# A change to a kernel

A Trainium2 kernel in raw Bass. Each change is traced through the code before it is run; then its result is given, and at the end why.

## The inputs

From the reference program:

~~~python
kernel_name = 'mk_perceiver_d2_seqx_r8_900b1e'
~~~

The reference program's inputs, by name, type and shape:

~~~text
x: float32 [16, 32, 256]
ctx_2048: float32 [16, 512, 256]
mask_BxS2_ik0: int32 [16, 512]
L0_xattn_wq: float32 [256, 256]
L0_xattn_bq: float32 [256]
L0_xattn_wkv: float32 [512, 256]
L0_xattn_bkv: float32 [512]
L0_xattn_wp: float32 [256, 256]
L0_xattn_bp: float32 [256]
L0_attn_Wq: float32 [256, 2048]
L0_attn_Wk: float32 [256, 2048]
L0_attn_Wv: float32 [256, 2048]
L0_attn_Wo: float32 [2048, 256]
L0_attn_lambda_q1: float32 [64]
L0_attn_lambda_k1: float32 [64]
L0_attn_lambda_q2: float32 [64]
L0_attn_lambda_k2: float32 [64]
L0_attn_gn_weight: float32 [2048]
L0_attn_gn_bias: float32 [2048]
L0_ffn_w_gating: float32 [2, 256, 1024]
L0_ffn_w_linear: float32 [1024, 256]
L1_xattn_Wq: float32 [256, 256]
L1_xattn_bq: float32 [256]
L1_xattn_Wk: float32 [256, 256]
L1_xattn_bk: float32 [256]
L1_xattn_Wv: float32 [256, 256]
L1_xattn_bv: float32 [256]
L1_xattn_Wo: float32 [256, 256]
L1_xattn_bo: float32 [256]
L1_xattn_ln_gamma: float32 [256]
L1_xattn_ln_beta: float32 [256]
L1_xattn_residual_scale: float32 []
L1_attn_wq_down: float32 [256, 192]
L1_attn_q_norm_w: float32 [192]
L1_attn_wq_up: float32 [192, 2048]
L1_attn_wq_rope: float32 [192, 1024]
L1_attn_wkv_down: float32 [256, 64]
L1_attn_kv_norm_w: float32 [64]
L1_attn_wkv_up: float32 [64, 4096]
L1_attn_wk_rope: float32 [256, 64]
L1_attn_wo: float32 [2048, 256]
L1_ffn_w_fc: float32 [1024, 256]
L1_ffn_w_proj: float32 [256, 1024]
~~~

## The kernel

This version passes the check below. Parts that the changes do not touch are left out, as marked.

~~~python
import concourse.bass as bass
from concourse import mybir
from contextlib import ExitStack
F32 = mybir.dt.float32
BF16 = mybir.dt.bfloat16
FP8 = mybir.dt.float8e4
I32 = mybir.dt.int32
U32 = mybir.dt.uint32
U16 = mybir.dt.uint16
ALU = mybir.AluOpType
ACT = mybir.ActivationFunctionType
AX = mybir.AxisListType
P = 128
NB = 16
SQ = 32
D = 256
NC = D // P
ROWS = NB * SQ
NT = ROWS // P
BPT = P // SQ
KEYS = 512
KT = KEYS // P
H = 16
DH = D // H
# ... lines 25 to 33 left out
def wait(eng, sem, value):
    if isinstance(value, int) and value <= 0:
        return
    eng.wait_ge(sem, value)
class Chain:
    def __init__(self, eng, sem):
        self.eng, self.sem, self.n = eng, sem, 0
# ... lines 41 to 44 left out
    def mark(self, ins):
        self.n += 1
        ins.then_inc(self.sem, 1)
# ... lines 48 to 88 left out
        self.stats, self.y, self.at = 2 * NT * i, NT * i, sum(len(g) for g in GROUPS[:i])
        self.all = self.at + len(self.groups)
def norm_stats(nc, v, e, f, k, rows=None):
    ts = f.groups[k]
# ... lines 93 to 99 left out
    cols = slice(ts[0], ts[-1] + 1)
    nc.vector.tensor_scalar(e.ve[:, cols], e.mv[:, cols, 1], EPS, None, ALU.add).then_inc(e.s_var, 1)
def norm_power(nc, g, e, f, k):
    cols = slice(f.groups[k][0], f.groups[k][-1] + 1)
# ... lines 104 to 113 left out
def norm_turn(nc, pe, e, f, k, bank):
    ts = f.groups[k]
# ... lines 116 to 121 left out
def norm_cols(nc, act, e, f, k, bank, dst, scale=None, saturate=None):
    ts = f.groups[k]
# ... lines 124 to 151 left out
def xattn(nc, e, take, sem, L0, d):
    nm, me = ("x0", X0) if L0 else ("x1", X1)
    f = e.fronts[me]
    after = e.fronts[me + 1] if me + 1 < e.stages else None
# ... lines 156 to 158 left out
    s_qbd, s_scores, s_exp = sem(f"{nm}_qbd"), sem(f"{nm}_scores"), sem(f"{nm}_exp")
    s_mx = sem(f"{nm}_max" if L0 else f"{nm}_clipped")
    s_pv, s_o, s_rc, s_ones = sem(f"{nm}_pv"), sem(f"{nm}_o"), sem(f"{nm}_rc"), sem(f"{nm}_ones")
# ... lines 162 to 165 left out
    s_rows, s_res, s_xb = sem(f"{nm}_out_rows"), sem(f"{nm}_taken"), sem(f"{nm}_x_bias")
    if L0:
        s_pT, s_pT_act, s_pT_dve = sem("x0_pT"), sem("x0_pT_act"), sem("x0_pT_dve")
# ... lines 169 to 171 left out
    KVB = 5
    kT = [take([P, NC, KEYS], segment=0) for _ in range(KVB)]
    va = [take([P, KT, H, VW], segment=0) for _ in range(KVB)]
    if not L0:
        kT.append(take([P, NC, KEYS], segment=2))
# ... lines 177 to 190 left out
    if L0:
# ... lines 192 to 194 left out
        pT = [take([P, KT, P]) for _ in range(2)]
# ... lines 196 to 203 left out
    B = e.B
    U, S, T, O = (B[0], B[1]), (B[2], B[3], B[4], B[5]), (B[4], B[5]), (B[6], B[7])
# ... lines 206 to 215 left out
    def load_early(sp, n):
        cols = lambda a: a.rearrange("(c p) n -> p c n", p=P)
        for dst, src in ((wkv[:, :, 0:D], cols(d.wkT)), (wkv[:, :, D:2 * D], cols(d.wvT))):
# ... lines 219 to 223 left out
    def load_rest(sp):
        cols = lambda a: a.rearrange("(c p) n -> p c n", p=P)
# ... lines 226 to 233 left out
        for dst, src in loads:
# ... lines 235 to 244 left out
    def separate(g, b):
        wait(g, s_scores, 4 * (b - 1))
        for h in range(NC):
            cols = qT[:, h, b * SQ:(b + 1) * SQ]
# ... lines 249 to 283 left out
    def unit_pe(pe, u):
# ... lines 285 to 287 left out
        bank = U[i % 2]
# ... lines 289 to 316 left out
    def scores_cols(pe, b, kp):
# ... lines 318 to 322 left out
        for kk in range(2):
            for h in range(NC):
                for r in range(2):
                    k, a = 2 * kp + kk, slice(64 * r, 64 * r + 64)
                    ins = nc.tensor.matmul(S[2 * kp + r][:, (2 * kk + h) * P:(2 * kk + h + 1) * P],
# ... lines 328 to 436 left out
    def queries(pe):
# ... lines 438 to 504 left out
    def unit_act(act, u):
        b, i = u // 4, u % 4
        act.wait_ge(s_unit, u + 1)
        if i < 2:
            ins = nc.scalar.activation(kT[home(b)][:, i, :], U[i % 2], ACT.Identity, bias=bk[:, i:i + 1])
        else:
            ins = nc.scalar.activation(va[home(b)][:, 2 * i - 4:2 * i - 2, :, 0:DH],
                                       U[i % 2].rearrange("p (k h w) -> p k h w", k=2, h=H), ACT.Copy)
        ins.then_inc(s_ev[i % 2], 1)
    def unit_dve(v, u):
        b, i = u // 4, u % 4
        v.wait_ge(s_unit, u + 1)
        if i < 2:
            ins = nc.vector.tensor_scalar(kT[home(b)][:, i, :], U[i % 2], bk[:, i:i + 1], None, ALU.add)
        else:
            ins = nc.vector.tensor_copy(va[home(b)][:, 2 * i - 4:2 * i - 2, :, 0:DH],
# ... lines 521 to 526 left out
    def exp_cols(act, b, k):
# ... lines 528 to 530 left out
        nc.scalar.activation(pTk[b % 2][k], clip[k // 2][:, k % 2, :], ACT.Exp, bias=mb[:, b, k:k + 1],
                             scale=m01[:, b, k:k + 1]).then_inc(s_exp, 1)
# ... lines 533 to 631 left out
    def clip_cols(v, b, i):
# ... lines 633 to 635 left out
        dst = clip[kp].rearrange("p k (h r n) -> p (k h) r n", h=NC, r=2)[:, :, r, :]
# ... lines 637 to 737 left out
    def dve(v, done):
        if L0:
            for k in range(2):
                norm_stats(nc, v, e, f, k)
            for k in range(2):
                nc.vector.memset(O[k][:, 0:G * SQ], 0.0).then_inc(s_ones, 1)
# ... lines 744 to 752 left out
            nc.vector.tensor_copy(wqT.rearrange("p c n -> p (c n)"), B[2]).then_inc(s_wT_out, 1)
# ... lines 754 to 758 left out
        nc.vector.tensor_scalar(qT[:, 1, :], B[5], bq[:, 1:2], DH ** -0.5, ALU.add, ALU.mult).then_inc(s_qT_out, 1)
        if L0:
            v.wait_ge(s_wT, 2)
            nc.vector.tensor_copy(wpT.rearrange("p c n -> p (c n)"), B[3]).then_inc(s_wT_out, 1)
# ... lines 763 to 773 left out
        last = NT - 1
# ... lines 775 to 795 left out
DV = 2 * DA
LAMBDA_INIT = 0.8
PAIRS = H // 2
def attn(nc, e, take, sem, d):
    s_w = sem("a0_weights")
    f, after = e.fronts[A0], e.fronts[F0] if F0 < e.stages else None
    s_wv, s_small_in, s_w_in = sem("a0_wv_in"), sem("a0_small_in"), [sem(f"a0_wqk_in{i}") for i in range(2)]
    s_proj, s_qkv = sem("a0_proj"), sem("a0_qkv_act")
    s_scores = sem("a0_scores")
    s_sub, s_exp, s_soft, s_pr, s_pT = (sem(f"a0_{n}") for n in ("sub", "exp", "softmax", "probs", "pT"))
    s_pv, s_gn, s_var, s_rstd, s_norm = (sem(f"a0_{n}") for n in ("pv", "gn", "gn_var", "gn_rstd", "normed"))
    s_turn, s_oT, s_zero, s_lam, s_lamexp, s_centre, s_rows = (
        sem(f"a0_{n}") for n in ("turn", "oT", "zero", "lam_sums", "lam_exp", "centred", "out_rows"))
# ... lines 809 to 811 left out
    qT, kT = ([take([P, ROWS]) for _ in range(2)] for _ in range(2))
# ... lines 813 to 815 left out
    pT = [take([P, NT, P]) for _ in range(2)]
    gst, gve, grs = take([P, 2, 6]), take([P, NT]), [take([P, NT]) for _ in range(2)]
    nrm, oT = ([take([P, NT, DV]) for _ in range(2)] for _ in range(2))
    lv, lp, ls, le, nlam = take([P, 4, DA]), take([P, 2, DA]), take([P, 2]), take([P, 2]), take([P, 1])
    wmean = take([P, NC, 2])
    B = e.B
    PROJ, OB, TB, ACC = (B[0], B[1]), B[4], B[5], (B[6], B[7])
    SC = e.psum[:, 2:4, 0:NT * SQ].rearrange("p c (t k) -> p c t k", t=NT)
    N_W = 7
    gw_scale = 1.0 - LAMBDA_INIT
    def load_early(sp):
# ... lines 827 to 829 left out
        for dst, src in ((gw, d.L0_attn_gn_weight), (gb, d.L0_attn_gn_bias)):
            sp.dma_start(dst, src.rearrange("(h p) -> p h", p=P), allow_slow_non_contiguous=True).then_inc(s_small_in, 16)
    def load_pair(sp, p):
        if p >= 2:
            sp.wait_ge(s_proj, 6 * (p - 2) + 4)
        for dst, w in ((wq, d.L0_attn_Wq), (wk, d.L0_attn_Wk)):
            src = w.rearrange("(c p) (j f) -> p c j f", p=P, j=PAIRS)
            sp.dma_start(dst[p % 2], src[:, :, p, :]).then_inc(s_w_in[p % 2], 16)
    def load_out(sp):
        sp.dma_start(wo, d.L0_attn_Wo.rearrange("(h p) n -> p h n", p=P)).then_inc(s_w, 16)
    def centre_dve(v, p):
# ... lines 841 to 843 left out
        nc.vector.tensor_reduce(wmean, w, AX.X, ALU.add).then_inc(s_centre, 1)
# ... lines 845 to 847 left out
        for c in range(NC):
            ins = nc.vector.tensor_tensor(w[:, c], w[:, c], wmean[:, c, :].unsqueeze(2).to_broadcast([P, 2, DV]), ALU.subtract)
            if c == NC - 1:
                ins.then_inc(s_centre, 1)
    def small_dve(v):
        v.wait_ge(s_small_in, 16 * 6)
        e.ch.link(nc.vector.tensor_tensor(lp, lv[:, 0:2, :], lv[:, 2:4, :], ALU.mult))
        nc.vector.tensor_reduce(ls, lp, AX.X, ALU.add).then_inc(s_lam, 1)
# ... lines 856 to 861 left out
    def pool(g):
        for u in range(2):
            nc.gpsimd.memset(pT[u].rearrange("p t k -> p (t k)"), 0.0).then_inc(s_zero, 1)
# ... lines 865 to 884 left out
    def project(pe, g):
# ... lines 886 to 888 left out
        wait(pe, s_qkv, g - 1 if g >= EARLY + 2 else g - EARLY + 1)
        bank = PROJ[g % 2]
# ... lines 891 to 896 left out
        else:
            if g == 4:
                pe.wait_ge(s_centre, 3 * PAIRS)
# ... lines 900 to 904 left out
    def scores(pe, h):
        u = h % 2
        pe.wait_ge(s_qkv, 6 * (h // 2) + 2 * u + 2)
        wait(pe, s_sub, h)
# ... lines 909 to 915 left out
        last.then_inc(s_scores, 1)
    def values(pe, h):
        p, u = h // 2, h % 2
        pe.wait_ge(s_pT, 4 * h + 4)
        pe.wait_ge(s_qkv, 6 * p + 6)
        wait(pe, s_norm, h)
# ... lines 922 to 924 left out
        last.then_inc(s_pv, 1)
    def turn(pe, h):
        pe.wait_ge(s_norm, h + 1)
        wait(pe, s_oT, h)
# ... lines 929 to 931 left out
    def out_rows(pe, h):
        pe.wait_ge(s_oT, h + 1)
        for t in range(NT):
            ins = nc.tensor.matmul(ACC[t // 2][:, (t % 2) * D:(t % 2 + 1) * D], oT[h % 2][:, t, :], wo[:, h, :],
                                   start=(h == 0 and t % 2 == 0),
                                   stop=(h == H - 1 and t % 2 == 1))
            if t % 2:
                ins.then_inc(s_rows, 1)
    def units(*numbers):
        return numbers if X1 < e.stages else ()
    def pe(pe):
        pe.wait_ge(e.s_yT_out, f.all)
        for g in range(EARLY):
            project_part(pe, g, slice(HEAD, ROWS)).then_inc(s_proj, 1)
# ... lines 946 to 958 left out
        pe.wait_ge(s_qkv, 6 * PAIRS)
# ... lines 960 to 968 left out
    def copy_projected(act, g):
# ... lines 970 to 973 left out
        if j < 4:
            wait(act, s_scores, 2 * p + j // 2 - 1)
            dst = (qT, kT)[j % 2][j // 2]
        else:
            wait(act, s_pv, 2 * p - 2)
            dst = va[p % 2][:, 2 * j - 8:2 * j - 6, :].rearrange("p t f -> p (t f)")
        nc.scalar.activation(dst, home(g), ACT.Copy).then_inc(s_qkv, 1)
    def copy_oT(act, h):
        act.wait_ge(s_turn, h + 1)
        wait(act, s_rows, 2 * (h - 1))
        nc.scalar.activation(oT[h % 2].rearrange("p t r -> p (t r)"), TB, ACT.Identity,
                             bias=gb[:, h:h + 1], scale=gw[:, h:h + 1]).then_inc(s_oT, 1)
    def act(act):
# ... lines 987 to 989 left out
        for h in range(H):
            g = 3 * h + 2
            act.wait_ge(s_sub, h + 1)
            nc.scalar.activation(ex[h % 2], sc[h % 2], ACT.Exp, scale=DA ** -0.5).then_inc(s_exp, 1)
# ... lines 994 to 1007 left out
    def statistics(v, h):
        v.wait_ge(s_pv, h + 1)
# ... lines 1010 to 1013 left out
        wait(v, s_rstd, h)
        m2 = gst.rearrange("p a (t k) -> p (a t) k", t=2)[:, :, 2]
        nc.vector.tensor_scalar(gve, m2, 1.0 / DV, EPS, ALU.mult, ALU.add).then_inc(s_var, 1)
    def normalise(v, h):
        v.wait_ge(s_rstd, h + 1)
        wait(v, s_turn, h - 1)
        nc.vector.tensor_tensor(nrm[h % 2], OB.rearrange("p (t f) -> p t f", t=NT),
                                grs[h % 2].unsqueeze(2).to_broadcast([P, NT, DV]), ALU.mult).then_inc(s_norm, 1)
    def softmax_top(v, h):
        u = h % 2
        v.wait_ge(s_scores, h + 1)
        nc.vector.tensor_reduce(mx, SC, AX.X, ALU.max).then_inc(s_soft, 1)
        v.wait_ge(s_soft, 5 * h + 1)
        nc.vector.tensor_tensor(sc[u], SC, mx.unsqueeze(3).to_broadcast([P, 2, NT, SQ]), ALU.subtract).then_inc(s_sub, 1)
    over_keys = lambda x: x.rearrange("p c t -> p (c t)").unsqueeze(2).to_broadcast([P, 2 * NT, SQ])
    flat = lambda x: x.rearrange("p c t k -> p (c t) k")
    def softmax_rest(v, h):
        u = h % 2
        v.wait_ge(s_exp, h + 1)
        nc.vector.tensor_reduce(sm, ex[u], AX.X, ALU.add).then_inc(s_soft, 1)
        v.wait_ge(s_soft, 5 * h + 2)
        nc.vector.reciprocal(sm, sm).then_inc(s_soft, 1)
        v.wait_ge(s_soft, 5 * h + 3)
        nc.vector.tensor_scalar(sm[:, 1, :], sm[:, 1, :], nlam, None, ALU.mult).then_inc(s_soft, 1)
        v.wait_ge(s_soft, 5 * h + 4)
        nc.vector.tensor_tensor(flat(ex[u]), flat(ex[u]), over_keys(sm), ALU.mult).then_inc(s_soft, 1)
        v.wait_ge(s_soft, 5 * h + 5)
        nc.vector.tensor_tensor(pr, ex[u][:, 0, :, :], ex[u][:, 1, :, :], ALU.add).then_inc(s_pr, 1)
        v.wait_ge(s_pr, h + 1)
        wait(v, s_pv, h - 1)
        for k in range(BPT):
            a = 32 * k
            nc.vector.transpose(pT[u][a:a + 32, :, a:a + 32], pr[a:a + 32, :, :]).then_inc(s_pT, 1)
    def dve(v, done):
# ... lines 1048 to 1061 left out
        def residual(t):
            v.wait_ge(s_rows, 2 * (H - 1) + t // 2 + 1)
# ... lines 1064 to 1074 left out
HID = 1024
HT = HID // P
def ffn0(nc, e, take, sem, d):
    f, after = e.fronts[F0], e.fronts[X1] if X1 < e.stages else None
    s_w, s_w8, s_gate, s_up, s_gate_bf, s_gelu, s_up_bf, s_prod, s_act, s_rows = (
        sem(f"f0_{n}") for n in ("weights", "w8", "gate", "up", "gate_bf16", "gelu", "up_bf16", "product", "acts", "out_rows"))
    wg, wl = take([P, 2, NC, HID]), take([P, HT, D])
# ... lines 1082 to 1089 left out
    B = e.B
    TB, ACC = (B[4], B[5]), (B[6], B[7])
    def load(sp):
        sp.dma_start(wg, d.L0_ffn_w_gating.rearrange("g (c p) n -> p g c n", p=P)).then_inc(s_w, 16)
        sp.dma_start(wl, d.L0_ffn_w_linear.rearrange("(c p) n -> p c n", p=P)).then_inc(s_w, 16)
    flat = lambda a: a.rearrange("p g c n -> p (g c n)")
    def cast_act(act, k):
        if k == 4:
            act.wait_ge(s_w, 32)
        for n in {4 + i: (i,) for i in range(8)}.get(k, ()):
            part = slice(512 * n, 512 * n + 512)
            nc.scalar.activation(flat(wg8)[:, part], flat(wg)[:, part], ACT.Copy, saturate=False).then_inc(s_w8, 1)
        for n in {11: (0,), 12: (1,), 13: (2,), 14: (3,)}.get(k, ()):
            part = slice(2 * n, 2 * n + 2)
            nc.scalar.activation(wl8[:, part, :], wl[:, part, :], ACT.Copy, saturate=False).then_inc(s_w8, 1)
# ... lines 1105 to 1114 left out
    def gate_up(pe, h):
        if h >= HT:
            return
        for j, (signal, used) in enumerate(((s_gate, s_gate_bf), (s_up, s_up_bf))):
            wait(pe, used, h - 1)
            bank = B[2 + 2 * (h % 2) + j]
# ... lines 1121 to 1124 left out
    def out_rows(pe, h):
        pe.wait_ge(s_act, h + 1)
        for t in range(NT):
            ins = nc.tensor.matmul(ACC[t // 2][:, (t % 2) * D:(t % 2 + 1) * D], acts[:, h, t * P:(t + 1) * P], wl8[:, h, :],
                                   start=(h == 0 and t % 2 == 0), stop=(h == HT - 1 and t % 2 == 1))
            if t % 2:
                ins.then_inc(s_rows, 1)
# ... lines 1132 to 1151 left out
    def act(act):
# ... lines 1153 to 1156 left out
        for h in range(HT):
            act.wait_ge(s_gate, h + 1)
            nc.scalar.activation(gb[h % 2], B[2 + 2 * (h % 2)], ACT.Copy).then_inc(s_gate_bf, 1)
            act.wait_ge(s_up, h + 1)
            wait(act, s_prod, h - 1)
            nc.scalar.activation(ub[h % 2], B[3 + 2 * (h % 2)], ACT.Copy).then_inc(s_up_bf, 1)
# ... lines 1163 to 1168 left out
    def dve(v, done):
# ... lines 1170 to 1176 left out
        for k in range(2):
            v.wait_ge(s_rows, 2 * (HT - 1) + k + 1)
# ... lines 1179 to 1186 left out
def ffn1(nc, e, take, sem, d):
    f = e.fronts[F1]
    s_w, s_m, s_all, s_h, s_relu, s_y8, s_scale, s_top, s_z, s_h8, s_rows, s_final = (
        sem(f"f1_{n}") for n in ("weights", "max", "all_max", "hidden", "relu", "y8", "scale", "hidden_max",
# ... lines 1191 to 1196 left out
    wmx, mx, amax, scale, inv, both = (take([P, 4], segment=0) for _ in range(6))
# ... lines 1198 to 1206 left out
    B = e.B
    TOP, ACC = (B[2], B[0]), (B[6], B[7])
# ... lines 1209 to 1241 left out
    def top_pe(pe, i):
        pe.wait_ge(s_m, 2 + i)
        nc.tensor.transpose(TOP[i][:, 0:P], spread, e.ident).then_inc(s_all, 1)
    def pe(pe):
# ... lines 1246 to 1252 left out
        for h in range(HT):
            wait(pe, s_relu, h - 3)
            wait(pe, s_top, h - 3)
# ... lines 1256 to 1261 left out
        for h in range(HT + 1):
            for part, i, first, final in ((high8, h, h == 0, False), (low8, h - 1, False, h == HT)):
# ... lines 1264 to 1266 left out
                for t in range(NT):
                    ins = nc.tensor.matmul(ACC[t // 2][:, (t % 2) * D:(t % 2 + 1) * D], part[:, i, t * P:(t + 1) * P], wp8[:, i, :],
                                           start=(first and t % 2 == 0), stop=(final and t % 2 == 1))
                    if final and t % 2:
                        ins.then_inc(s_rows, 1)
    def act(act):
        for k in range(2):
            act.wait_ge(e.s_y, f.y + 2 * k + 2)
            nc.scalar.activation(flat(e.X[:, 2 * k:2 * k + 2, :]), ACC[k], ACT.Copy).then_inc(s_kept, 1)
# ... lines 1276 to 1278 left out
        for h in range(HT):
            act.wait_ge(s_h, h + 1)
            act.wait_ge(s_top, h + 1)
            nc.scalar.activation(hid[:, h, :], B[2 + h % 4], ACT.Relu, scale=both[:, 0:1]).then_inc(s_relu, 1)
        act.wait_ge(s_scale, 2)
        for h in range(HT):
            wait(act, s_h8, 2 * h - 3)
            nc.scalar.activation(z[h % 3], hid[:, h, :], ACT.Square, scale=both[:, 2:3]).then_inc(s_z, 1)
    def all_max(v, i):
        nc.vector.tensor_copy(spread, mx[:, i:i + 1].to_broadcast([P, P])).then_inc(s_m, 1)
# ... lines 1289 to 1291 left out
    def round_rows(v):
        parts = []
        for k in range(2):
            cols = slice(k * 2 * P, (k + 1) * 2 * P)
            parts.append((z1[:, :, cols], step[:, k], y8[:, :, cols]))
        for k, (x, st, _) in enumerate(parts):
            v.wait_ge(e.s_yT_out, f.at + k + 1)
# ... lines 1299 to 1310 left out
    def dve(v, done):
# ... lines 1312 to 1323 left out
        for h in range(HT):
            v.wait_ge(s_h, h + 1)
            nc.vector.tensor_reduce(hmx[:, h:h + 1], B[2 + h % 4], AX.X, ALU.max).then_inc(s_top, 1)
# ... lines 1327 to 1336 left out
        e.ch.mark(nc.vector.scalar_tensor_tensor(out=both[:, 1:2], in0=scale[:, H_:H_ + 1], scalar=2.0,
                                                 in1=scale[:, P_:P_ + 1], op0=ALU.mult, op1=ALU.mult))
        for h in range(HT + 1):
            if h < HT:
# ... lines 1341 to 1343 left out
                wait(v, s_h8, 2 * h - 3)
                e.ch.mark(nc.vector.tensor_scalar(low[u], z[u], HALF_MIN, HALF_SHIFT, ALU.min, ALU.add))
# ... lines 1346 to 1349 left out
        for t in range(NT):
            v.wait_ge(s_rows, t // 2 + 1)
            v.wait_ge(s_kept, 2)
            nc.vector.scalar_tensor_tensor(out=e.X[:, t, :], in0=ACC[t // 2][:, (t % 2) * D:(t % 2 + 1) * D],
                                           scalar=both[:, 1:2], in1=e.X[:, t, :], op0=ALU.mult, op1=ALU.add)\
# ... lines 1355 to 1357 left out
        for t in range(NT):
            sp.wait_ge(s_final, t + 1)
            sp.dma_start(out[t * P:(t + 1) * P, :], e.X[:, t, :]).then_inc(e.s_done, 16)
    return Named(load=load, pool=pool, pe=pe, act=act, dve=dve, weights_dve=weights_dve, weights_pool=weights_pool, store=store)
NOPE, ROPE, VDIM = 128, 64, 128
HR = ROPE // 2
QR, KR = 192, 64
QR1 = QR - P
DW = QR + KR + 3 * ROPE
MLA_EPS = 1e-6
def mla(nc, e, take, sem, d):
    f, after = e.fronts[M1], e.fronts[F1] if F1 < e.stages else None
# ... lines 1370 to 1418 stand in the diff
        for dst, src in loads:
            sp.dma_start(dst, src, allow_slow_non_contiguous=True).then_inc(s_w, 16)
        for dst, src in ((wqu, d.wq_upT.rearrange("(h p) n -> p h n", p=P)),
# ... lines 1422 to 1428 stand in the diff
        flat = lambda a: a[:, at, :].rearrange("p t a -> p (t a)")
        g.wait_ge(s_ms, 1 if ts is HEAD else 2)
        nc.gpsimd.tensor_tensor(flat(rr), flat(ms), e.neghalf2[:, 0:2 * len(ts)], ALU.pow).then_inc(s_rms, 1)
    def during_x1_pool(g):
        mean_power(g, HEAD)
    def pool(g):
        mean_power(g, LAST)
        g.wait_ge(s_lat, 2)
        for u in range(2):
            nc.gpsimd.memset(pT[u].rearrange("p c t k -> p (c t k)"), 0.0).then_inc(s_zero, 1)
        if after:
            for k in range(len(after.groups)):
                norm_power(nc, g, e, after, k)
    def fold(pe, j):
        bank = FOLD[j % 2]
        if j == 0:
            pe.wait_ge(s_head_in, 16 * N_HEADS)
        wait(pe, s_wf, 3 * (j - 1))
        for i in range(2):
            h = 2 * j + i
# ... lines 1449 to 1455 stand in the diff
        last.then_inc(s_prep, 1)
    def down(pe, t):
        if t == 0:
            pe.wait_ge(s_w, 16 * N_W)
        pe.wait_ge(e.s_yT_out, f.at + t + 1)
        for c in range(NC):
            last = nc.tensor.matmul(DOWN[t][:, 0:DW], e.yT[:, c, t * P:(t + 1) * P], wd[:, c, :],
                                    start=(c == 0), stop=(c == NC - 1))
        last.then_inc(s_down, 1)
    def during_x1_pe(pe, k):
        if k == 0:
            fold(pe, 0), fold(pe, 1)
        elif k == 1:
            down(pe, 0), down(pe, 1)
        elif k == 2:
            down(pe, 2)
        else:
            for j in range(2, PAIRS - 1):
                fold(pe, j)
    def turn_latents(pe, ts):
        k = 0 if ts is HEAD else 1
        pe.wait_ge(s_lat, k + 1)
        for t in ts:
            r = slice((t - ts[0]) * P, (t - ts[0] + 1) * P)
# ... lines 1480 to 1502 stand in the diff
        for t in range(NT):
            if t and j + 2 < PAIRS:
# ... lines 1505 to 1516 stand in the diff
        pe.wait_ge(s_pT, 4 * j + 4)
# ... lines 1518 to 1524 stand in the diff
        pe.wait_ge(s_oT, j + 1)
        for k in banks:
            for t in range(2 * k, 2 * k + 2):
                last = nc.tensor.matmul(ACC[k][:, (t % 2) * D:(t % 2 + 1) * D], oT[j % 2][:, t * P:(t + 1) * P], wvo[:, j, :],
                                        start=(j == 0 and t % 2 == 0), stop=(j == PAIRS - 1 and t % 2 == 1))
            last.then_inc(s_rows, 1)
    def add_rows(pe, k):
        if after:
            for t in (2 * k, 2 * k + 1):
                nc.tensor.matmul(e.ACC[k][:, (t % 2) * D:(t % 2 + 1) * D], e.ident, e.X[:, t, :], start=False, stop=False)
    def pe(pe):
        down(pe, 3)
        turn_latents(pe, HEAD)
        fold(pe, PAIRS - 1)
        pe.wait_ge(s_wf, 3 * PAIRS)
        turn_latents(pe, LAST)
# ... lines 1541 to 1547 stand in the diff
        pe.wait_ge(s_mask, 1)
        pe.wait_ge(s_zero, 2)
        for j in range(PAIRS):
            scores(pe, j)
            if j:
                values(pe, j - 1)
            if 1 < j < PAIRS - 2:
                out_rows(pe, j - 2, 0, 1)
        add_rows(pe, 0)
        out_rows(pe, PAIRS - 2, 0, 1)
        add_rows(pe, 1)
        values(pe, PAIRS - 1)
        out_rows(pe, PAIRS - 1, 0, 1)
# ... lines 1561 to 1568 stand in the diff
        for i, (a, b) in enumerate(((0, QR), (QR, QR + KR))):
            nc.scalar.activation(junk[:, 2 * t + i, 0:b - a], DOWN[t][:, a:b], ACT.Square, accum_out=ss[:, t, i:i + 1])\
              .then_inc(s_sq, 1)
    def during_x1_act(act, k):
        if k == 0:
            copy_fold(act, 0)
        elif k == 1:
            copy_fold(act, 1), squares(act, 0)
        elif k == 2:
            squares(act, 1), squares(act, 2)
        else:
            for j in range(2, PAIRS - 1):
                copy_fold(act, j)
    def copy_latents(act, k):
# ... lines 1583 to 1596 stand in the diff
        nc.scalar.activation(oT[j % 2], OB, ACT.Identity, scale=vvec).then_inc(s_oT, 1)
    def act(act):
        squares(act, 3)
# ... lines 1600 to 1623 stand in the diff
        bc = lambda x: x.rearrange("p c t -> p (c t)").unsqueeze(2).to_broadcast([P, 2 * NT, SQ])
        flat = lambda x: x.rearrange("p c t k -> p (c t) k")
        v.wait_ge(s_scores, j + 1)
# ... lines 1627 to 1633 stand in the diff
        nc.vector.reciprocal(sm, sm).then_inc(s_soft, 1)
        v.wait_ge(s_soft, 3 * j + 3)
        nc.vector.tensor_tensor(flat(pr), flat(ex[u]), bc(sm), ALU.mult).then_inc(s_pr, 1)
        v.wait_ge(s_pr, j + 1)
        wait(v, s_pv, j - 1)
        for k in range(BPT):
# ... lines 1640 to 1645 stand in the diff
        for dst, table, a in ((t1, cosr, QR + KR), (t2, sinr, QR + KR + ROPE)):
# ... lines 1647 to 1657 stand in the diff
        for i, n in enumerate((QR, KR)):
            e.ch.mark(nc.vector.tensor_scalar(ms[:, at, i], ss[:, at, i], 1.0 / n, MLA_EPS, ALU.mult, ALU.add))
        e.ch.join()
        v.sem_inc(s_ms, 1)
    def latent_rows(v, ts):
        n, at = len(ts), slice(ts[0], ts[-1] + 1)
# ... lines 1664 to 1675 stand in the diff
            mean_squares(v, HEAD)
        else:
            latent_rows(v, HEAD)
    def turned_latents(v, k):
# ... lines 1680 to 1686 stand in the diff
        v.sem_inc(s_lat, 1)
        mean_squares(v, LAST)
        rope_rows(v, LAST)
        latent_rows(v, LAST)
        e.ch.join()
# ... lines 1692 to 1699 stand in the diff
        if after:
            for k in range(2):
                v.wait_ge(s_rows, 2 * (PAIRS - 1) + k + 1)
                if k:
                    v.sem_inc(done, 1)
                norm_stats(nc, v, e, after, k, e.sums)
            return
        def residual(t):
            v.wait_ge(s_rows, 2 * (PAIRS - 1) + t // 2 + 1)
            return nc.vector.tensor_tensor(e.X[:, t, :], ACC[t // 2][:, (t % 2) * D:(t % 2 + 1) * D], e.X[:, t, :], ALU.add)
        finish(nc, v, e, residual, after, done)
    return Named(load=load, pool=pool, pe=pe, act=act, dve=dve, during_x1_pe=during_x1_pe, during_x1_act=during_x1_act,
                 during_x1_dve=during_x1_dve, during_x1_pool=during_x1_pool)
def build(nc, d, out, stages=6):
    with ExitStack() as ctx:
        def sb(name, shape, dt=F32):
            return ctx.enter_context(nc.sbuf_tensor(name, shape, dt))
        def sem(name):
            return ctx.enter_context(nc.semaphore(name))
        psum = ctx.enter_context(nc.psum_tensor("psum", [P, 8, 512], F32))
        arena = sb("arena", [P, WORDS])
        neghalf = sb("neg_half", [P, 2 * NT])
        e = Named(
            X=sb("x_rows", [P, NT, D])[:, :, :], Y=sb("y_rows", [P, NT, D])[:, :, :],
            yT=sb("y_cols", [P, NC, ROWS])[:, :, :],
            stats=sb("ln_stats", [P, NT, 6])[:, :, :], mv=sb("ln_mean_var", [P, NT, 2])[:, :, :],
            ve=sb("ln_var_eps", [P, NT])[:, :], rstd=sb("ln_rstd", [P, NT])[:, :],
            neghalf=neghalf[:, 0:NT], neghalf2=neghalf[:, :], ident=sb("ident", [P, P])[:, :],
# ... lines 1728 to 1730 left out
            psum=psum, B=[psum[:, i, :] for i in range(8)], ACC=(psum[:, 6, :], psum[:, 7, :]),
# ... lines 1732 to 1741 left out
        def _(sp):
            sp.dma_start(e.X, d.x.rearrange("(t p) d -> p t d", p=P)).then_inc(s_x, 16)
            phases[X0].load_early(sp, 1)
            sp.dma_start(e.ident, d.ident).then_inc(s_const, 16)
# ... lines 1746 to 1761 left out
            if ph(X1):
                sp.wait_ge(done[A0], 1)
                def beside_x1(b):
# ... lines 1765 to 1768 left out
                    if b == 13 and ph(M1):
                        sp.wait_ge(done[F0], 1)
                        sp.wait_ge(phases[X1].s_pv, 4 * 6)
# ... lines 1772 to 1818 left out
def kernel(**inputs):
    import numpy as np
    import concourse.bacc as bacc
    from concourse.bass_utils import run_bass_kernel_spmd as run
    a = {k: np.asarray(v) for k, v in inputs.items()}
    T = lambda w: np.ascontiguousarray(w.T)
    a["x"] = a["x"].reshape(ROWS, D)
    wkv = a.pop("L0_xattn_wkv")
    a["L0_wkT"], a["L0_wvT"] = T(wkv[:D]), T(wkv[D:])
    for n in ("Wq", "Wk", "Wv", "Wo"):
        a[f"L1_xattn_{n}T"] = T(a.pop(f"L1_xattn_{n}"))
    a["L1_xattn_residual_scale"] = a["L1_xattn_residual_scale"].reshape(1)
    a["ctxT"] = a.pop("ctx_2048").transpose(0, 2, 1)
    a["maskT"] = a.pop("mask_BxS2_ik0").reshape(NB, KT, P).transpose(2, 0, 1)
    part = np.arange(P)
    a["ident"] = np.eye(P, dtype=np.float32)
    a["headmask"] = (part[:, None] // DH % HG == np.arange(HG)[None, :]).astype(np.float32)
    a["L1_ffn_w_fcT"], a["L1_ffn_w_projT"] = T(a.pop("L1_ffn_w_fc")), T(a.pop("L1_ffn_w_proj"))
    a["wq_upT"], a["wkv_upT"] = T(a.pop("L1_attn_wq_up")), T(a.pop("L1_attn_wkv_up"))
    halves = lambda w, heads: np.ascontiguousarray(
        w.reshape(-1, heads, HR, 2).transpose(0, 1, 3, 2)).reshape(w.shape)
    a["wq_rope_halves"], a["wk_rope_halves"] = halves(a.pop("L1_attn_wq_rope"), H), halves(a.pop("L1_attn_wk_rope"), 1)
    pos = np.arange(SQ, dtype=np.float32)
    ang = pos[:, None] * (np.float32(1.0) / np.float32(10000.0) ** (np.arange(0, ROPE, 2, dtype=np.float32) / ROPE))
    cos, sin = np.cos(ang).astype(np.float32), np.sin(ang).astype(np.float32)
# ... lines 1844 to 1850 stand in the diff
    nc = bacc.Bacc("TRN2", target_bir_lowering=False, num_devices=1)
    arrays, d = {}, {}
    for name, v in a.items():
        v = np.ascontiguousarray(v)
        arrays[f"in_{name}"] = v
        d[name] = nc.dram_tensor(f"in_{name}", v.shape, mybir.dt.from_np(v.dtype), kind="ExternalInput").ap()
    out = nc.dram_tensor("out_x", (ROWS, D), F32, kind="ExternalOutput").ap()
    build(nc, Named(d), out, min(STAGES, len(PHASES)))
    r = run(nc, [arrays], core_ids=[0])
    return r.results[0]["out_x"].reshape(NB, SQ, D)
~~~

## The check

Each version is built for the chip and then run in the instruction-level simulator with its race detector on. The run must end, and the outputs must be finite and agree with the reference within bounds. A version can fail by a data race, a semaphore race, a deadlock, NaN or inf, wrong values, a read of memory that it has not written, or a refusal by the build. The simulator fills memory that was never written with NaN and refuses most reads of bytes that still belong to an earlier tile.

## Change 1, to the kernel above

~~~diff
--- before.py
+++ after.py
@@ -1370,49 +1370,51 @@
     (s_w, s_head_in, s_down, s_sq, s_ms, s_rms, s_lat, s_cols, s_qc_act, s_qc_dve, s_kv_act, s_kv_dve, s_zero, s_mask) = (
         sem(f"m1_{n}") for n in ("weights", "heads_in", "down", "squares", "mean_sq", "rms", "latent_rows", "latent_cols",
                                  "qcT_act", "qcT_dve", "kvT_act", "kvT_dve", "zero", "mask"))
-    (s_prep, s_wf, s_qr, s_ql, s_q_act, s_rope, s_scores, s_sub, s_exp, s_soft, s_pr, s_pT, s_pv, s_oT, s_rows) = (
-        sem(f"m1_{n}") for n in ("fold", "fold_act", "q_rope", "q_lat", "q_act", "rope", "scores", "sub", "exp", "softmax",
+    (s_prep, s_wf, s_q, s_rope, s_scores, s_sub, s_exp, s_soft, s_pr, s_pT, s_pv, s_oT, s_rows) = (
+        sem(f"m1_{n}") for n in ("fold", "fold_act", "queries", "rope", "scores", "sub", "exp", "softmax",
                                  "probs", "pT", "pv", "oT", "out_rows"))
     early = lambda shape, dt=F32: take(shape, dt, segment=None)
     late = lambda shape, dt=F32: take(shape, dt, segment=2)
     heads = early([P, H * (QR + 2 * KR + D)])
-    wr = early([P, 2, H * ROPE])
+    wq0, wq1 = early([P, PAIRS, 4, KR]), early([P, PAIRS, 2, KR])
     wd = early([P, NC, DW])
-    qnw, vvec = early([P, 2]), early([P, 1])
+    qnw, vvec, vhalf = early([P, 2]), early([P, 1]), early([P, 1])
     cosr, sinr = early([P, 2 * ROPE]), early([P, 2 * ROPE])
     rope = early([P, 2, SQ])
     mask32, identm = early([P, 2, P]), early([P, 2, P], BF16)
-    wl = late([P, PAIRS, 2, P])
     wvo = late([P, PAIRS, D])
-    qc, krow = late([P, NT, QR]), late([P, 3, NT, 2 * KR])
+    qc, krow = late([P, NT, QR]), late([P, NT, KR + 2 * ROPE])
     junk = late([P, 2 * NT, QR], BF16)
     ss, ms, rr = late([P, NT, 2]), late([P, NT, 2]), late([P, NT, 2])
     t1, t2 = late([P, NT, 2 * ROPE]), late([P, NT, 2 * ROPE])
-    qcT, kT = late([P, 2, ROWS]), late([P, 3, ROWS])
+    qcT, kT = late([P, 2, ROWS]), late([P, 2, ROWS])
     part = lambda a, n, w: heads[:, a:a + H * w].rearrange("p (h n) -> p h n", n=w)
     wqu, wuk, wuv, wo = (part(a * H, H, w) for a, w in ((0, QR), (QR, KR), (QR + KR, KR), (QR + 2 * KR, D)))
-    ql, qcos, qsin = ([heads[:, (3 * u + i) * ROWS:(3 * u + i + 1) * ROWS] for u in range(3)] for i in range(3))
-    oT = [heads[:, (9 + u) * ROWS:(10 + u) * ROWS] for u in range(2)]
+    place = lambda i: heads[:, i * ROWS:(i + 1) * ROWS]
+    both, turned = ([[place(4 * u + 2 * k + i) for i in range(2)] for u in range(3)] for k in range(2))
+    oT = [place(12 + u) for u in range(2)]
     sc, ex = ([late([P, 2, NT, SQ]) for _ in range(2)] for _ in range(2))
     pr, mx, sm = late([P, 2, NT, SQ]), late([P, 2, NT]), late([P, 2, NT])
     pT = [late([P, 2, NT, P]) for _ in range(2)]
     B = e.B
-    FOLD, DOWN, QRB, QLB, OB, ACC = (B[0], B[1]), (B[2], B[3], B[4], B[5]), (B[5], B[1]), B[0], B[2], (B[6], B[7])
+    FOLD, DOWN, QB, OB, ACC = (B[0], B[1]), (B[2], B[3], B[4], B[5]), (B[0], B[1], B[5]), B[2], (B[6], B[7])
     HEAD, LAST = (0, 1, 2), (NT - 1,)
     head, last = slice(0, LAST[0] * P), slice(LAST[0] * P, ROWS)
-    LAT = ([B[i][:, head] for i in (7, 6, 2, 3, 4)],
-           [B[i][:, a * P:(a + 1) * P] for i, a in ((5, 0), (0, 0), (5, 1), (5, 2), (0, 1))])
+    LAT = ([B[i][:, head] for i in (7, 6, 2, 3)],
+           [B[i][:, a * P:(a + 1) * P] for i, a in ((5, 0), (0, 0), (5, 1), (0, 1))])
     SC = e.psum[:, 3:5, 0:NT * SQ].rearrange("p c (t k) -> p c t k", t=NT)
-    N_W, N_HEADS = 12, 6
+    N_W, N_HEADS = 13, 7
     SCALE = (NOPE + ROPE) ** -0.5
     half = lambda r: slice(64 * r, 64 * r + 64)
     def load(sp):
         cols = lambda a: a.rearrange("(c p) n -> p c n", p=P)
+        rope_of = lambda i: d.wq_rope_halves[P:QR, :].rearrange("p (j i w) -> p i j w", i=2, w=ROPE)[:, i]
         loads = [(wd[:, :, 0:QR], cols(d.L1_attn_wq_down)), (wd[:, :, QR:QR + KR], cols(d.L1_attn_wkv_down)),
                  (wd[:, :, QR + KR:], cols(d.wk_rope_turned)),
                  (qnw[:, 0:1], d.L1_attn_q_norm_w[0:P].unsqueeze(1)), (qnw[half(0), 1:2], d.L1_attn_q_norm_w[P:QR].unsqueeze(1)),
                  (qnw[half(1), 1:2], d.L1_attn_q_norm_w[P:QR].unsqueeze(1)),
                  (vvec[half(0), :], d.L1_attn_kv_norm_w.unsqueeze(1)), (vvec[half(1), :], d.L1_attn_kv_norm_w.unsqueeze(1)),
+                 (vhalf[half(0), :], d.L1_attn_kv_norm_w.unsqueeze(1)),
                  (cosr, d.rope_rows[0]), (sinr, d.rope_rows[1]), (rope, d.rope_cols),
                  (mask32, d.causal)]
         assert len(loads) == N_W
@@ -1422,7 +1424,8 @@
                          (wuk, d.wkv_upT.rearrange("(h a p) n -> p a h n", p=P, a=2)[:, 0]),
                          (wuv, d.wkv_upT.rearrange("(h a p) n -> p a h n", p=P, a=2)[:, 1]),
                          (wo, d.L1_attn_wo.rearrange("(h p) n -> p h n", p=P)),
-                         (wr[:, 0, :], d.wq_rope_halves[0:P, :]), (wr[0:QR1, 1, :], d.wq_rope_halves[P:QR, :])):
+                         (wq0[:, :, 1::2, :], d.wq_rope_halves[0:P, :].rearrange("p (j i w) -> p j i w", i=2, w=ROPE)),
+                         (wq1[half(0), :, 1, :], rope_of(0)), (wq1[half(1), :, 1, :], rope_of(1))):
             sp.dma_start(dst, src).then_inc(s_head_in, 16)
     def mean_power(g, ts):
         at = slice(ts[0], ts[-1] + 1)
@@ -1449,7 +1452,7 @@
             nc.tensor.matmul(bank[:, KR * i:KR * (i + 1)], wqu[:, h, 0:P], wuk[:, h, :], start=True, stop=True)
         for i in range(2):
             h = 2 * j + i
-            nc.tensor.matmul(bank[half(1), P + KR * i:P + KR * (i + 1)], wqu[:, h, P:QR], wuk[:, h, :], start=True, stop=True)
+            nc.tensor.matmul(bank[half(i), P:P + KR], wqu[:, h, P:QR], wuk[:, h, :], start=True, stop=True)
         for i in range(2):
             h = 2 * j + i
             last = nc.tensor.matmul(bank[half(i), 2 * P:2 * P + D], wuv[:, h, :], wo[:, h, :], start=True, stop=True)
@@ -1480,23 +1483,22 @@
             nc.tensor.transpose(LAT[k][0][:, r], qc[:, t, 0:P], e.ident)
             for i in range(2):
                 nc.tensor.matmul(LAT[k][1][half(i), r], qc[:, t, P:QR], e.ident, start=True, stop=True)
-            for i in range(3):
-                ins = nc.tensor.transpose(LAT[k][2 + i][:, r], krow[:, i, t, :], e.ident)
+            for i in range(2):
+                ins = nc.tensor.transpose(LAT[k][2 + i][:, r], krow[:, t, i * KR:i * KR + P], e.ident)
         ins.then_inc(s_cols, 1)
     def queries(pe, j, i):
-        cols = slice(j * P, (j + 1) * P)
-        if i == 0:
-            wait(pe, s_rope, 2 * (j - 1))
-            nc.tensor.matmul(QRB[j % 2], wr[:, 0, cols], qcT[:, 0, :], start=True, stop=False)
-        elif i == 1:
-            wait(pe, s_q_act, j)
-            nc.tensor.matmul(QLB, wl[:, j, 0, :], qcT[:, 0, :], start=True, stop=False)
-        else:
-            nc.tensor.matmul(QRB[j % 2], wr[half(0), 1, cols], qcT[half(0), 1, :], start=False, stop=True).then_inc(s_qr, 1)
-            nc.tensor.matmul(QLB, wl[half(1), j, 1, :], qcT[half(1), 1, :], start=False, stop=True).then_inc(s_ql, 1)
+        n = 2 * j + i
+        if i < 2:
+            wait(pe, s_rope, 2 * (n - 2))
+            nc.tensor.matmul(QB[n % 3], wq0[:, j, 2 * i:2 * i + 2, :].rearrange("p a w -> p (a w)"), qcT[:, 0, :],
+                             start=True, stop=False)
+        else:
+            for i in range(2):
+                nc.tensor.matmul(QB[(2 * j + i) % 3], wq1[half(i), j, :, :].rearrange("p a w -> p (a w)"), qcT[half(i), 1, :],
+                                 start=False, stop=True).then_inc(s_q, 1)
     def scores(pe, j):
-        pe.wait_ge(s_q_act, j + 1)
-        pe.wait_ge(s_rope, 2 * j + 2)
+        u = j % 3
+        pe.wait_ge(s_rope, 4 * j + 4)
         wait(pe, s_sub, j)
         for c in range(2):
             nc.tensor.matmul(B[3 + c][:, 0:NT * SQ], identm[half(c), 0, :], identm[half(c), 1, :], start=True, stop=False)
@@ -1505,12 +1507,13 @@
                 queries(pe, j + 2, t - 1)
             elif t % 2:
                 out_rows(pe, j - 2, t // 2)
-            for i, q in enumerate((ql, qcos, qsin)):
+            for i, rows in enumerate((slice(0, P), half(1))):
                 for c in range(2):
                     for k in range(BPT):
                         r = slice(t * P + k * SQ, t * P + (k + 1) * SQ)
-                        last = nc.tensor.matmul(B[3 + c][k * SQ:(k + 1) * SQ, t * SQ:(t + 1) * SQ], q[j % 3][half(c), r],
-                                                kT[half(c), i, r], start=False, stop=(i == 2 and t == NT - 1))
+                        last = nc.tensor.matmul(B[3 + c][k * SQ:(k + 1) * SQ, t * SQ:(t + 1) * SQ],
+                                                (both, turned)[i][u][c][rows, r], kT[rows, i, r],
+                                                start=False, stop=(i == 1 and t == NT - 1))
         last.then_inc(s_scores, 1)
     def values(pe, j):
         u = j % 2
@@ -1518,7 +1521,7 @@
         wait(pe, s_oT, j)
         for t in range(NT):
             for c in range(2):
-                last = nc.tensor.matmul(OB[half(c), t * P:(t + 1) * P], krow[:, 0, t, 0:KR], pT[u][:, c, t, :],
+                last = nc.tensor.matmul(OB[half(c), t * P:(t + 1) * P], krow[:, t, 0:KR], pT[u][:, c, t, :],
                                         start=True, stop=True)
         last.then_inc(s_pv, 1)
     def out_rows(pe, j, *banks):
@@ -1541,7 +1544,7 @@
         pe.wait_ge(s_qc_act, 2)
         pe.wait_ge(s_qc_dve, 2)
         pe.wait_ge(s_kv_dve, 2)
-        pe.wait_ge(s_kv_act, 4)
+        pe.wait_ge(s_kv_act, 2)
         for j in range(2):
             for i in range(3):
                 queries(pe, j, i)
@@ -1561,8 +1564,8 @@
     def copy_fold(act, j):
         act.wait_ge(s_prep, j + 1)
         bank = FOLD[j % 2]
-        nc.scalar.activation(wl[:, j, 0, :], bank[:, 0:P], ACT.Copy).then_inc(s_wf, 1)
-        nc.scalar.activation(wl[half(1), j, 1, :], bank[half(1), P:2 * P], ACT.Copy).then_inc(s_wf, 1)
+        nc.scalar.activation(wq0[:, j, 0::2, :], bank[:, 0:P].rearrange("p (i w) -> p i w", i=2), ACT.Copy).then_inc(s_wf, 1)
+        nc.scalar.activation(wq1[:, j, 0, :], bank[:, P:P + KR], ACT.Copy).then_inc(s_wf, 1)
         nc.scalar.activation(wvo[:, j, :], bank[:, 2 * P:2 * P + D], ACT.Copy).then_inc(s_wf, 1)
     def squares(act, t):
         act.wait_ge(s_down, t + 1)
@@ -1583,14 +1586,7 @@
         act.wait_ge(s_cols, k + 1)
         cols = (head, last)[k]
         nc.scalar.activation(qcT[:, 0, cols], LAT[k][0], ACT.Identity, scale=qnw[:, 0:1]).then_inc(s_qc_act, 1)
-        nc.scalar.activation(kT[:, 0, cols], LAT[k][2], ACT.Identity, scale=vvec).then_inc(s_kv_act, 1)
-        nc.scalar.activation(kT[:, 1, cols], LAT[k][3], ACT.Copy).then_inc(s_kv_act, 1)
-    def copy_query(act, j):
-        if j >= PAIRS:
-            return
-        act.wait_ge(s_ql, j + 1)
-        wait(act, s_scores, j - 2)
-        nc.scalar.activation(ql[j % 3], QLB, ACT.Copy).then_inc(s_q_act, 1)
+        nc.scalar.activation(kT[:, 0, cols], LAT[k][2], ACT.Identity, scale=vhalf).then_inc(s_kv_act, 1)
     def copy_oT(act, j):
         act.wait_ge(s_pv, j + 1)
         wait(act, s_rows, 2 * (j - 1))
@@ -1600,24 +1596,23 @@
         copy_latents(act, 0)
         copy_fold(act, PAIRS - 1)
         copy_latents(act, 1)
-        copy_query(act, 0)
-        copy_query(act, 1)
         for j in range(PAIRS):
             if j:
                 copy_oT(act, j - 1)
             act.wait_ge(s_sub, j + 1)
             nc.scalar.activation(ex[j % 2], sc[j % 2], ACT.Exp, scale=SCALE).then_inc(s_exp, 1)
-            copy_query(act, j + 2)
         copy_oT(act, PAIRS - 1)
-    def rotate(v, j):
+    def rotate(v, j, i):
         if j >= PAIRS:
             return
-        v.wait_ge(s_qr, j + 1)
+        n = 2 * j + i
+        v.wait_ge(s_q, n + 1)
         wait(v, s_scores, j - 2)
         blocks = lambda x: x.rearrange("p (n q) -> p n q", q=SQ)
-        for i, dst in enumerate((qcos, qsin)):
-            nc.vector.tensor_tensor(blocks(dst[j % 3]), blocks(QRB[j % 2]), rope[:, i, :].unsqueeze(1).to_broadcast([P, NB, SQ]),
-                                    ALU.mult).then_inc(s_rope, 1)
+        for k, rows in enumerate((slice(0, P), half(1))):
+            w = rows.stop - rows.start
+            nc.vector.tensor_tensor(blocks((both, turned)[k][j % 3][i][rows]), blocks(QB[n % 3][rows]),
+                                    rope[rows, k, :].unsqueeze(1).to_broadcast([w, NB, SQ]), ALU.mult).then_inc(s_rope, 1)
     def softmax(v, j):
         u = j % 2
         over_keys = lambda x: x.unsqueeze(3).to_broadcast([P, 2, NT, SQ])
@@ -1627,7 +1622,7 @@
         nc.vector.tensor_reduce(mx, SC, AX.X, ALU.max).then_inc(s_soft, 1)
         v.wait_ge(s_soft, 3 * j + 1)
         nc.vector.tensor_tensor(sc[u], SC, over_keys(mx), ALU.subtract).then_inc(s_sub, 1)
-        rotate(v, j + 2)
+        rotate(v, j + 2, 0)
         v.wait_ge(s_exp, j + 1)
         nc.vector.tensor_reduce(sm, ex[u], AX.X, ALU.add).then_inc(s_soft, 1)
         v.wait_ge(s_soft, 3 * j + 2)
@@ -1640,6 +1635,7 @@
             a = 32 * k
             nc.vector.transpose(pT[u][a:a + 32].rearrange("p c t k -> p (c t) k")[:, :, a:a + 32],
                                 flat(pr[a:a + 32])).then_inc(s_pT, 1)
+        rotate(v, j + 2, 1)
     def rope_rows(v, ts):
         n, at = len(ts), slice(ts[0], ts[-1] + 1)
         v.wait_ge(s_sq, 2 * (ts[-1] + 1))
@@ -1647,11 +1643,7 @@
             e.ch.mark(nc.vector.tensor_tensor(dst[:, at, :], e.psum[:, 2 + ts[0]:3 + ts[-1], a:a + 2 * ROPE],
                                               table.unsqueeze(1).to_broadcast([P, n, 2 * ROPE]), ALU.mult))
         e.ch.join()
-        twice = lambda x: x.unsqueeze(2).to_broadcast([P, n, 2, ROPE])
-        for i in range(2):
-            a = slice(i * ROPE, (i + 1) * ROPE)
-            e.ch.mark(nc.vector.tensor_tensor(krow[:, 1 + i, at, :].rearrange("p t (u f) -> p t u f", u=2),
-                                              twice(t1[:, at, a]), twice(t2[:, at, a]), ALU.add))
+        e.ch.mark(nc.vector.tensor_tensor(krow[:, at, KR:], t1[:, at, :], t2[:, at, :], ALU.add))
     def mean_squares(v, ts):
         at = slice(ts[0], ts[-1] + 1)
         v.wait_ge(s_sq, 2 * (ts[-1] + 1))
@@ -1664,12 +1656,12 @@
         v.wait_ge(s_rms, 1 if ts is HEAD else 2)
         e.ch.mark(nc.vector.tensor_tensor(qc[:, at, :], e.psum[:, 2 + ts[0]:3 + ts[-1], 0:QR],
                                           rr[:, at, 0].unsqueeze(2).to_broadcast([P, n, QR]), ALU.mult))
-        for i in range(2):
-            e.ch.mark(nc.vector.tensor_tensor(krow[:, 0, at, i * KR:(i + 1) * KR], e.psum[:, 2 + ts[0]:3 + ts[-1], QR:QR + KR],
-                                              rr[:, at, 1].unsqueeze(2).to_broadcast([P, n, KR]), ALU.mult))
+        e.ch.mark(nc.vector.tensor_tensor(krow[:, at, 0:KR], e.psum[:, 2 + ts[0]:3 + ts[-1], QR:QR + KR],
+                                          rr[:, at, 1].unsqueeze(2).to_broadcast([P, n, KR]), ALU.mult))
     def during_x1_dve(v, k):
         if k == 0:
             v.wait_ge(s_w, 16 * N_W)
+            nc.vector.memset(vhalf[half(1), :], 1.0)
             nc.vector.tensor_copy(identm, mask32).then_inc(s_mask, 1)
             rope_rows(v, (0,))
         elif k == 1:
@@ -1680,7 +1672,7 @@
         v.wait_ge(s_cols, k + 1)
         cols = (head, last)[k]
         nc.vector.tensor_scalar(qcT[:, 1, cols], LAT[k][1], qnw[:, 1:2], None, ALU.mult).then_inc(s_qc_dve, 1)
-        nc.vector.tensor_copy(kT[:, 2, cols], LAT[k][4]).then_inc(s_kv_dve, 1)
+        nc.vector.tensor_copy(kT[:, 1, cols], LAT[k][3]).then_inc(s_kv_dve, 1)
     def dve(v, done):
         rope_rows(v, (1, 2))
         e.ch.join()
@@ -1692,8 +1684,8 @@
         v.sem_inc(s_lat, 1)
         turned_latents(v, 0)
         turned_latents(v, 1)
-        rotate(v, 0)
-        rotate(v, 1)
+        for n in range(4):
+            rotate(v, n // 2, n % 2)
         v.wait_ge(s_zero, 2)
         for j in range(PAIRS):
             softmax(v, j)
@@ -1844,7 +1836,7 @@
     k = a.pop("wk_rope_halves")
     a["wk_rope_turned"] = np.concatenate([k, k[:, HR:], k[:, :HR], k], 1)
     a["rope_rows"] = np.stack([np.tile(np.concatenate(x, 1), (BPT, 1)) for x in ((cos, cos, cos, -cos), (-sin, sin, sin, sin))])
-    a["rope_cols"] = np.stack([np.tile(cos.T, (4, 1)), np.tile(sin.T, (4, 1))], 1)
+    a["rope_cols"] = np.stack([np.concatenate([np.ones((2 * HR, SQ), np.float32), np.tile(cos.T, (2, 1))]), np.tile(sin.T, (4, 1))], 1)
     row = part[:, None] % 64
     later = (row < SQ) & (row < part[None, :] % SQ)
     a["causal"] = np.stack([(row == part[None, :] % SQ).astype(np.float32), later * np.float32(-1e9)], 1)
~~~

### Trace

1. The diff in order.
 - Semaphores: `s_qr`, `s_ql`, `s_q_act` go and `s_q` comes.
 - Buffers: `wr` and `wl` become `wq0` [P,8,4,64] and `wq1` [P,8,2,64], both early; `vhalf` is new; `krow` is [P,4,192]; `kT` has 2 planes; `both`, `turned` and `oT` are slots of `heads`.
 - Banks: `QB` = B0, B1, B5; each `LAT` list has 4 places.
 - Counts: `N_W` 13, `N_HEADS` 7.
 - `load`: a `vhalf` DMA and new `wq0`/`wq1` DMAs.
 - PE: `fold`, `turn_latents`, `queries`, `scores`, `values`, and the `s_kv_act` wait.
 - ACT: `copy_fold`, `copy_latents`; `copy_query` is removed.
 - DVE: `rotate` is per head, `softmax` calls it twice, `rope_rows` and `latent_rows` write the new `krow`, a memset is added, and `turned_latents` and the prologue change.
 - Host: `rope_cols`.

2. DMA counts. The list has 3 `wd`, 3 `qnw`, 2 `vvec`, 1 `vhalf`, `cosr`, `sinr`, `rope` and `mask32`, which is 13. Heads: `wqu`, `wuk`, `wuv`, `wo`, `wq0` and two `wq1`, which is 7. Both constants agree.
 - `wq0[:, :, 1::2, :]` is [128,8,2,64], as is its source. `rope_of(i)` is [64,8,64], as is `wq1[half(i), :, 1, :]`. Innermost runs are 64 contiguous words.

3. Fold. `bank[:, 64i:64i+64]` holds head i for the first 128 rank rows. `bank[half(i), P:P+KR]` has M=64 and puts head i on half i, so all 128 partitions are written before `copy_fold` reads `bank[:, P:P+KR]`.
 - `wq0[:, j, 0::2, :]` takes both heads at indices 0 and 2, and `wq1[:, j, 0, :]` takes index 0. Three increments per fold still match `3 * (j - 1)` and `3 * PAIRS`.
 - Could the ACT writes meet the rope DMA in the same buffers? `fold` 0 waits for `16 * N_HEADS` and `copy_fold` waits on `s_prep`, so they are ordered.

4. Slots in `heads`. Its width is 16*576 = 9216 words, or 18 slots of 512. `4*u+2*k+i` runs over 0..11 without repeats, and `oT` takes 12 and 13.
 - Do these overwrite `wqu` or `wo` while a fold reads them? The first `rotate` waits for `s_q` 1, raised by a query matmul issued after the last fold. The Trainium skill (TensorE: Matmul & The Clock Gate) says matmuls complete in program order, so the folds are finished. `oT` is written later still.

5. Latents. `krow[:, t, 0:128]` is latent plus rope block A; columns 64:192 are blocks A and B. After transposing, `kT[:,0]` has latent on rows 0-63 and A on 64-127, and `kT[:,1]` has B on 64-127.
 - The former two `krow` sums used columns 0:64 and 64:128 of `t1+t2`; the single add gives the same blocks.
 - `values` reads `krow[:, t, 0:KR]`, the unscaled latent, and `vvec` is applied in `copy_oT`, as before.
 - `LAT[0]`: ACT reads B7 and B2, DVE reads B6 and B3. `LAT[1]`: ACT reads B5 twice, DVE reads B0 twice. No bank is shared between the two engines.
 - `s_kv_act` rises once per `copy_latents`, twice in all, and PE waits for 2.

6. `vhalf`. Half 0 comes from DMA, half 1 from `nc.vector.memset(vhalf[half(1), :], 1.0)`, which has no increment. Is the ACT read ordered behind it?
 - ACT waits `s_cols`, PE waits `s_lat`, and DVE raises `s_lat` only after `e.ch.join()` over marked instructions queued behind the memset. The skill calls the VectorE queue strict FIFO, and its page on the DVE says an op does not start until the previous pipe is empty. The later marked completions therefore cover the memset. The DMA half is covered by the `16 * N_W` wait.

7. Query arithmetic. Head i uses columns [latent, rope] of `wq0` with K=128, then `wq1[half(i)]` with K=64 against `qcT[half(i), 1]`. `qcT` plane 1 is duplicated over the halves. The result has latent on 0-63 and rope on 64-127.
 - `rope_cols` plane 0 is 64 rows of ones and 64 of cos; plane 1 is 128 rows of sin. `both` dotted with `kT[:,0]` gives latent plus cos terms; `turned` on half(1) dotted with `kT[half(1),1]` gives the sin terms. That equals the old sum of three.
 - The unwritten rows 0-63 of `turned` are never read, because both sides use `half(1)`.

8. Bank reuse in `queries`. n uses `QB[n % 3]`, whose former user n-3 is rotated when `s_rope` is 2(n-3)+2 = 2(n-2). The wait is exactly that.
 - First: n=0,1,2 need no wait, and n=3 waits for 2, met by `rotate` of n=0, whose `s_q` 1 was raised by the earlier `queries(0, 2)`. Before n=0, B0 and B5 are released by the four latent waits and B1 by `s_wf` 24.
 - j=0 inside `scores`: n=4 waits 4, n=5 waits 6; the prologue rotates reach 8.
 - j=3: n=10 waits 16, the value already needed by `scores(3)`; n=11 waits 18, that is rotate n=8 = (4,0), in `softmax(2)` before its exp wait. It needs `s_q` 9 from `scores(2)`.
 - Last: `scores(5)` issues n=14 and 15, waits 24 and 26; 26 is rotate n=12 in `softmax(4)`. For j=6 and 7 no query is issued and `rotate` returns.

9. Score waits. `scores(j)` needs 4j+4, all rotates through 2j+1. For j=7 that is 32: 16 rotates of 2. The final one, (7,1), ends `softmax(5)`, which needs `scores(5)`, exp 5 and `s_pv` 4. PE issues `values(4)` after `scores(5)` and before `scores(6)`, with pT 4 from `softmax(4)`. No cycle appears.
 - `rotate` for pair j+2 writes set (j+2)%3, last read by `scores(j-1)`; `wait(v, s_scores, j)` covers that. The old ACT query waits leave together with `s_ql` and `s_q_act`; no printed line still names them.

10. Row tiles. The skill warns that writes from different row tiles into one bank and quadrant collide. The masks go by half to B3 and B4, one half per bank. The next score matmuls use all 128 rows, overlapping either half, and the `turned` matmuls use half(1) only. Is any pair with disjoint rows and one tiling mode left unordered in one bank? For B3, inside one `scores` call the half(0) mask (M=128) and the half(1) `turned` matmuls (M=32) are likely of different tiling modes; from one call to the next `wait(pe, s_sub, j)` orders them. In `queries` the two half-row matmuls write different `QB` banks. Likely no collision follows.
 - The mask still starts each score bank, and the stop moves to i == 1, now the final contribution.

11. Legality. `rotate` takes PSUM and SBUF inputs starting at 0 or both at 64, one from PSUM only. The output is fp32 SBUF with shape [w,16,32]. Matmul outputs start at 0, 32, 64 or 96.

12. Space. Late shrinks by 2048+768+512 = 3328 words. Early grows by 1024+1 words, about 4 KiB. `WORDS` and `take` are left out, so no total can be formed and this remains open.

13. Weighing. Indices, counts, bank reuse and the rotation algebra all agree. The riskiest new access is the third-bank reuse in `queries`, closed by `wait(pe, s_rope, 2 * (n - 2))`; next is the unsignalled `vhalf` memset, closed by the join before `s_lat`. The residual doubt is the early arena space. The forecast is a pass.

Verdict before the run: it passes the check (chance of passing: 87 in 100).

### Result

The version passed the check. It also gave the right result on a Trainium2 chip.

## Why change 1 passed

A near version failed with a data race:

~~~text
PsumBankConflict: PSUM bank conflict (core 0): Activation READ(psum) and the earlier DVE READ(psum) both use PSUM bank 5, partitions 0-31, and nothing orders them: the earlier instruction is DVE instruction #809 and engine Activation is only synchronized with DVE instructions through #805.
Prior Instruction I-9154 : DVE TensorCopy out=[dt.float32@arena_set+19360:[[49400, 128], [1, 128]]] in=[dt.float32@psum_set+2816:[[4096, 128], [1, 128]]]  update:S[m1_kvT_dve]++1
[cut]
~~~

From that version to this one:

~~~diff
--- before.py
+++ after.py
@@ -1402,5 +1402,5 @@
     head, last = slice(0, LAST[0] * P), slice(LAST[0] * P, ROWS)
     LAT = ([B[i][:, head] for i in (7, 6, 2, 3)],
-           [B[i][:, a * P:(a + 1) * P] for i, a in ((5, 0), (0, 0), (5, 1), (5, 2))])
+           [B[i][:, a * P:(a + 1) * P] for i, a in ((5, 0), (0, 0), (5, 1), (0, 1))])
     SC = e.psum[:, 3:5, 0:NT * SQ].rearrange("p c (t k) -> p c t k", t=NT)
     N_W, N_HEADS = 13, 7
~~~

The easiest place to break is the bank split of the last row tile. After `act.wait_ge(s_cols, k + 1)` and `v.wait_ge(s_cols, k + 1)`, ScalarE and VectorE empty `LAT[1]` with nothing ordering one against the other. ScalarE reads `LAT[k][0]` and `LAT[k][2]`, at (5, 0) and (5, 1). VectorE reads `LAT[k][1]` and `LAT[k][3]`, at (0, 0) and, in this version, (0, 1). So each engine keeps its own bank.

The near version had (5, 2) as the fourth place. Its message names a DVE TensorCopy of 128 columns reading at psum_set+2816, and 5 * 512 + 256 = 2816. That is `nc.vector.tensor_copy(kT[:, 1, cols], LAT[k][3])` with k = 1. The ScalarE side is cut from the message; likely it is one of the two `copy_latents` reads in bank 5.

The rule comes from the message and from the PSUM skill page: two engines on one bank and quadrant collide, read against read included, even at disjoint columns.

Bank 0 is free for the new place: PE waits for `3 * PAIRS` fold copies before `turn_latents(pe, LAST)`. It is reused by `queries` only after `s_qc_dve` and `s_kv_dve` reach 2.

The trace in hindsight. The forecast was right. Step 5 decided it: "ACT reads B5 twice, DVE reads B0 twice", which is the property the near version lacked. Step 13 ranked other accesses as riskier and did not list this one.

Step 6 is false in its support: "an op does not start until the previous pipe is empty". The VectorE skill page adds that a next op that is not held starts earlier, and that the gap is no data-visibility fence. The pass shows only that the checker accepts the order of the `vhalf` memset.

Recounted and correct: 13 and 7 DMAs, 18 slots in `heads`, waits 16 and 18 at j=3, 24 and 26 at j=5, 32 at j=7, 3328 words less late and 1025 more early. Step 12 left the space open because of unprinted lines; the build settles that it fits.

To carry over. When PSUM places are reassigned and ScalarE and VectorE drain them after the same semaphore with nothing ordering one against the other, list the banks and quadrants each engine reads for every tile group and check that no bank and quadrant stands in both lists, even where both only read and the columns differ.
